# Hidden-layer high/low split in the first MLP stage: engine assignment and activation buffering

A Trainium2 kernel in raw Bass, reviewed for correctness before it was run.

## The reference

~~~python
import numpy as np
import jax
import jax.numpy as jnp
def _softmax(x, axis=-1):
    return jax.nn.softmax(x, axis=axis)
def _gelu(x):
    return jax.nn.gelu(x, approximate=True)
def _silu(x):
    return jax.nn.silu(x)
def _sigmoid(x):
    return jax.nn.sigmoid(x)
def _layernorm(x, axis=-1, eps=1e-05):
    m = jnp.mean(x, axis=axis, keepdims=True)
    v = jnp.var(x, axis=axis, keepdims=True)
    return (x - m) / jnp.sqrt(v + eps)
def _scatter_add(tgt, idx, src, axis=0):
    return tgt.at[idx].add(src)
def _segment_sum(src, seg, n):
    return jax.ops.segment_sum(src, seg, n)
kernel_name = 'mk_vit_tower_d2_tok_img768_r4_90d567'
def setup_inputs(seed: int=0):
    np.random.seed(seed)
    _w = jnp.asarray
    def _rec_inputs():
        import jax
        import jax.numpy as jnp
        _rk = jax.random.key(seed)
        x = -0.000356955 + 1 * jax.random.normal(jax.random.fold_in(_rk, 1), (64, 3, 224, 224), jnp.float32)
        return x
    x = _rec_inputs()
    def _L0_tok_setup():
        import jax, jax.numpy as jnp
        import numpy as np
        C, H, W_IMG = (3, 224, 224)
        NP = 14
        PS = H // NP
        D_IN = C * PS * PS
        D = 192
        SEQ = NP * NP + 1
        B = 128
        def _sinusoidal_pos_embed(seq_len, d):
            i = np.arange(seq_len, dtype=np.float64)[:, None]
            j = np.arange(d, dtype=np.float64)[None, :]
            angle = i / np.power(10000.0, (j - j % 2) / d)
            pe = np.where(j % 2 == 0, np.sin(angle), np.cos(angle))
            return jnp.asarray(pe, dtype=jnp.float32)
        key = jax.random.key(seed)
        kx, kw, kc = jax.random.split(key, 3)
        x = jax.random.normal(kx, (B, C, H, W_IMG), dtype=jnp.float32)
        W = jax.random.normal(kw, (D, D_IN), dtype=jnp.float32) * 0.02
        b = jnp.zeros((D,), dtype=jnp.float32)
        class_token = jax.random.uniform(kc, (1, D), dtype=jnp.float32)
        pos_embed = _sinusoidal_pos_embed(SEQ, D)
        return {'x': x, 'W': W, 'b': b, 'class_token': class_token, 'pos_embed': pos_embed}
    _L0_tok_all = _L0_tok_setup()
    _L0_tok_in = {k: v for k, v in _L0_tok_all.items() if k in ('W', 'b', 'class_token', 'pos_embed')}
    del _L0_tok_all
    def _L0_attn_setup():
        import jax, jax.numpy as jnp
        import numpy as np
        B, N, C = (64, 80, 192)
        NUM_HEADS = 12
        LENS_Z = 64
        SCALE = (C // NUM_HEADS) ** (-0.5)
        key = jax.random.key(seed)
        k1, k2, k3 = jax.random.split(key, 3)
        x = jax.random.normal(k1, (B, N, C), dtype=jnp.float32)
        proj_w = jax.random.normal(k2, (C, C), dtype=jnp.float32) * 0.02
        proj_b = jax.random.normal(k3, (C,), dtype=jnp.float32) * 0.02
        return {'x': x, 'proj_w': proj_w, 'proj_b': proj_b}
    _L0_attn_all = _L0_attn_setup()
    _L0_attn_in = {k: v for k, v in _L0_attn_all.items() if k in ('proj_w', 'proj_b')}
    del _L0_attn_all
    def _L0_ffn_setup():
        import math
        import jax, jax.numpy as jnp
        import numpy as np
        EMBED_CHOICES = [96, 144, 192]
        RATIO_CHOICES = [2, 3, 4]
        E_MAX = 192
        H_MAX = 768
        def new_gelu(x):
            c = math.sqrt(2.0 / math.pi)
            return 0.5 * x * (1.0 + jnp.tanh(c * (x + 0.044715 * x * x * x)))
        def _mixed_coeffs(alpha_e, alpha_r):
            h_idx = jnp.arange(H_MAX)
            d_idx = jnp.arange(E_MAX)
            C0 = jnp.zeros((H_MAX, E_MAX), jnp.float32)
            c0b = jnp.zeros((H_MAX,), jnp.float32)
            C1 = jnp.zeros((E_MAX, H_MAX), jnp.float32)
            c1b = jnp.zeros((E_MAX,), jnp.float32)
            for i, e in enumerate(EMBED_CHOICES):
                m_in = (d_idx < e).astype(jnp.float32)
                for j, r in enumerate(RATIO_CHOICES):
                    a = alpha_e[i] * alpha_r[j]
                    m_out = (h_idx < r * e).astype(jnp.float32)
                    C0 = C0 + a * (m_out[:, None] * m_in[None, :])
                    c0b = c0b + a * m_out
                    C1 = C1 + a * (m_in[:, None] * m_out[None, :])
                    c1b = c1b + a * m_in
            return (C0, c0b, C1, c1b)
        key = jax.random.key(seed)
        ks = jax.random.split(key, 6)
        x = jax.random.normal(ks[0], (8, 512, E_MAX), jnp.float32)
        w_fc = jax.random.normal(ks[1], (H_MAX, E_MAX), jnp.float32) * 0.02
        b_fc = jnp.zeros((H_MAX,), jnp.float32)
        w_proj = jax.random.normal(ks[2], (E_MAX, H_MAX), jnp.float32) * 0.02
        b_proj = jnp.zeros((E_MAX,), jnp.float32)
        alpha_e = jax.nn.softmax(jax.random.normal(ks[3], (3,), jnp.float32))
        alpha_r = jax.nn.softmax(jax.random.normal(ks[4], (3,), jnp.float32))
        return {'x': x, 'w_fc': w_fc, 'b_fc': b_fc, 'w_proj': w_proj, 'b_proj': b_proj, 'alpha_e': alpha_e, 'alpha_r': alpha_r}
    _L0_ffn_all = _L0_ffn_setup()
    _L0_ffn_in = {k: v for k, v in _L0_ffn_all.items() if k in ('w_fc', 'b_fc', 'w_proj', 'b_proj', 'alpha_e', 'alpha_r')}
    del _L0_ffn_all
    def _L1_attn_setup():
        import jax, jax.numpy as jnp
        import numpy as np
        HEADS = 12
        DIM_HEAD = 64
        PATCHES = 196
        DIM = 192
        BATCH = 8
        FRAMES = 16
        TOKENS = FRAMES * PATCHES + 1
        def _mhsa(q, k, v, scale):
            s = jnp.einsum('ghid,ghjd->ghij', q, k) * scale
            a = jax.nn.softmax(s, axis=-1)
            return jnp.einsum('ghij,ghjd->ghid', a, v)
        key = jax.random.key(seed)
        k1, k2, k3 = jax.random.split(key, 3)
        x = jax.random.normal(k1, (BATCH, TOKENS, DIM), dtype=jnp.float32)
        W_qkv = jax.random.normal(k2, (DIM, 3 * HEADS * DIM_HEAD), dtype=jnp.float32) * 0.02
        W_0 = jax.random.normal(k3, (HEADS * DIM_HEAD, DIM), dtype=jnp.float32) * 0.02
        return {'x': x, 'W_qkv': W_qkv, 'W_0': W_0}
    _L1_attn_all = _L1_attn_setup()
    _L1_attn_in = {k: v for k, v in _L1_attn_all.items() if k in ('W_qkv', 'W_0')}
    del _L1_attn_all
    def _L1_ffn_setup():
        import jax, jax.numpy as jnp
        import numpy as np
        QN, QP = (-8, 7)
        def round_pass(x):
            return x + jax.lax.stop_gradient(jnp.round(x) - x)
        def _quant_act(x, alpha_a):
            a = alpha_a.mean()
            return round_pass(jnp.clip(x / a, QN, QP))
        def _quant_w(w, alpha_w):
            return round_pass(jnp.clip(w / alpha_w[:, None], QN, QP))
        key = jax.random.key(seed)
        ks = jax.random.split(key, 9)
        B, S, D, H = (16, 256, 192, 768)
        def unif(k, shape):
            return jax.random.uniform(k, shape, jnp.float32, 0.02, 0.1)
        return {'x0': jax.random.normal(ks[0], (B, S, D), jnp.float32), 'w1': jax.random.normal(ks[1], (H, D), jnp.float32) * 0.02, 'b1': jax.random.normal(ks[2], (H,), jnp.float32) * 0.02, 'alpha_w1': unif(ks[3], (H,)), 'alpha_a1': unif(ks[4], (D,)), 'w2': jax.random.normal(ks[5], (D, H), jnp.float32) * 0.02, 'b2': jax.random.normal(ks[6], (D,), jnp.float32) * 0.02, 'alpha_w2': unif(ks[7], (D,)), 'alpha_a2': unif(ks[8], (H,))}
    _L1_ffn_all = _L1_ffn_setup()
    _L1_ffn_in = {k: v for k, v in _L1_ffn_all.items() if k in ('w1', 'b1', 'alpha_w1', 'alpha_a1', 'w2', 'b2', 'alpha_w2', 'alpha_a2')}
    del _L1_ffn_all
    return {'x': x, 'L0_tok_W': _L0_tok_in['W'], 'L0_tok_b': _L0_tok_in['b'], 'L0_tok_class_token': _L0_tok_in['class_token'], 'L0_tok_pos_embed': _L0_tok_in['pos_embed'], 'L0_attn_proj_w': _L0_attn_in['proj_w'], 'L0_attn_proj_b': _L0_attn_in['proj_b'], 'L0_ffn_w_fc': _L0_ffn_in['w_fc'], 'L0_ffn_b_fc': _L0_ffn_in['b_fc'], 'L0_ffn_w_proj': _L0_ffn_in['w_proj'], 'L0_ffn_b_proj': _L0_ffn_in['b_proj'], 'L0_ffn_alpha_e': _L0_ffn_in['alpha_e'], 'L0_ffn_alpha_r': _L0_ffn_in['alpha_r'], 'L1_attn_W_qkv': _L1_attn_in['W_qkv'], 'L1_attn_W_0': _L1_attn_in['W_0'], 'L1_ffn_w1': _L1_ffn_in['w1'], 'L1_ffn_b1': _L1_ffn_in['b1'], 'L1_ffn_alpha_w1': _L1_ffn_in['alpha_w1'], 'L1_ffn_alpha_a1': _L1_ffn_in['alpha_a1'], 'L1_ffn_w2': _L1_ffn_in['w2'], 'L1_ffn_b2': _L1_ffn_in['b2'], 'L1_ffn_alpha_w2': _L1_ffn_in['alpha_w2'], 'L1_ffn_alpha_a2': _L1_ffn_in['alpha_a2']}
def reference(x, L0_tok_W, L0_tok_b, L0_tok_class_token, L0_tok_pos_embed, L0_attn_proj_w, L0_attn_proj_b, L0_ffn_w_fc, L0_ffn_b_fc, L0_ffn_w_proj, L0_ffn_b_proj, L0_ffn_alpha_e, L0_ffn_alpha_r, L1_attn_W_qkv, L1_attn_W_0, L1_ffn_w1, L1_ffn_b1, L1_ffn_alpha_w1, L1_ffn_alpha_a1, L1_ffn_w2, L1_ffn_b2, L1_ffn_alpha_w2, L1_ffn_alpha_a2):
    import jax
    import jax.numpy as jnp
    def _L0_tok_ref(x, W, b, class_token, pos_embed):
        import jax, jax.numpy as jnp
        import numpy as np
        C, H, W_IMG = (3, 224, 224)
        NP = 14
        PS = H // NP
        D_IN = C * PS * PS
        D = 192
        SEQ = NP * NP + 1
        B = 128
        def _sinusoidal_pos_embed(seq_len, d):
            i = np.arange(seq_len, dtype=np.float64)[:, None]
            j = np.arange(d, dtype=np.float64)[None, :]
            angle = i / np.power(10000.0, (j - j % 2) / d)
            pe = np.where(j % 2 == 0, np.sin(angle), np.cos(angle))
            return jnp.asarray(pe, dtype=jnp.float32)
        n = x.shape[0]
        p = x.reshape(n, C, NP, PS, NP, PS)
        p = p.transpose(0, 2, 4, 1, 3, 5).reshape(n, NP * NP, D_IN)
        tokens = jnp.einsum('npd,hd->nph', p, W) + b
        cls = jnp.broadcast_to(class_token[None], (n, 1, D))
        tokens = jnp.concatenate([cls, tokens], axis=1)
        return tokens + pos_embed[None]
    def _L0_attn_ref(x, proj_w, proj_b):
        import jax, jax.numpy as jnp
        import numpy as np
        B, N, C = (64, 80, 192)
        NUM_HEADS = 12
        LENS_Z = 64
        SCALE = (C // NUM_HEADS) ** (-0.5)
        q = x[:, :LENS_Z]
        k = x[:, LENS_Z:]
        v = k
        attn = jnp.einsum('bqc,bkc->bqk', q, k) * SCALE
        attn = jax.nn.softmax(attn, axis=-1)
        out = jnp.einsum('bqk,bkc->bqc', attn, v)
        out = jnp.transpose(out, (0, 2, 1)).reshape(out.shape[0], -1, C)
        out = out @ proj_w.T + proj_b
        return jnp.concatenate([out, k], axis=1)
    def _L0_ffn_ref(x, w_fc, b_fc, w_proj, b_proj, alpha_e, alpha_r):
        import math
        import jax, jax.numpy as jnp
        import numpy as np
        EMBED_CHOICES = [96, 144, 192]
        RATIO_CHOICES = [2, 3, 4]
        E_MAX = 192
        H_MAX = 768
        def new_gelu(x):
            c = math.sqrt(2.0 / math.pi)
            return 0.5 * x * (1.0 + jnp.tanh(c * (x + 0.044715 * x * x * x)))
        def _mixed_coeffs(alpha_e, alpha_r):
            h_idx = jnp.arange(H_MAX)
            d_idx = jnp.arange(E_MAX)
            C0 = jnp.zeros((H_MAX, E_MAX), jnp.float32)
            c0b = jnp.zeros((H_MAX,), jnp.float32)
            C1 = jnp.zeros((E_MAX, H_MAX), jnp.float32)
            c1b = jnp.zeros((E_MAX,), jnp.float32)
            for i, e in enumerate(EMBED_CHOICES):
                m_in = (d_idx < e).astype(jnp.float32)
                for j, r in enumerate(RATIO_CHOICES):
                    a = alpha_e[i] * alpha_r[j]
                    m_out = (h_idx < r * e).astype(jnp.float32)
                    C0 = C0 + a * (m_out[:, None] * m_in[None, :])
                    c0b = c0b + a * m_out
                    C1 = C1 + a * (m_in[:, None] * m_out[None, :])
                    c1b = c1b + a * m_in
            return (C0, c0b, C1, c1b)
        C0, c0b, C1, c1b = _mixed_coeffs(alpha_e, alpha_r)
        W0 = w_fc * C0
        b0 = b_fc * c0b
        h = jnp.einsum('bte,he->bth', x, W0) + b0
        h = new_gelu(h)
        W1 = w_proj * C1
        b1 = b_proj * c1b
        out = jnp.einsum('bth,eh->bte', h, W1) + b1
        return out
    def _L1_attn_ref(x, W_qkv, W_0):
        import jax, jax.numpy as jnp
        import numpy as np
        HEADS = 12
        DIM_HEAD = 64
        PATCHES = 196
        DIM = 192
        BATCH = 8
        FRAMES = 16
        TOKENS = FRAMES * PATCHES + 1
        def _mhsa(q, k, v, scale):
            s = jnp.einsum('ghid,ghjd->ghij', q, k) * scale
            a = jax.nn.softmax(s, axis=-1)
            return jnp.einsum('ghij,ghjd->ghid', a, v)
        b, t, _ = x.shape
        h, dh, p = (HEADS, DIM_HEAD, PATCHES)
        scale = dh ** (-0.5)
        qkv = x @ W_qkv
        qkv = qkv.reshape(b, t, dh, 3, h)
        q = jnp.transpose(qkv[:, :, :, 0, :], (0, 3, 1, 2))
        k = jnp.transpose(qkv[:, :, :, 1, :], (0, 3, 1, 2))
        v = jnp.transpose(qkv[:, :, :, 2, :], (0, 3, 1, 2))
        cls_q, q3 = (q[:, :, :1], q[:, :, 1:])
        out_cls = _mhsa(cls_q, k, v, scale)
        cls_k, k3 = (k[:, :, :1], k[:, :, 1:])
        cls_v, v3 = (v[:, :, :1], v[:, :, 1:])
        f = (t - 1) // p
        def space_rearrange(z):
            z = z.reshape(b, h, f, p, dh)
            return jnp.transpose(z, (0, 2, 1, 3, 4)).reshape(b * f, h, p, dh)
        q_sep = space_rearrange(q3)
        k_sep = space_rearrange(k3)
        v_sep = space_rearrange(v3)
        cls_k = jnp.repeat(cls_k, f, axis=0)
        cls_v = jnp.repeat(cls_v, f, axis=0)
        kk = jnp.concatenate((cls_k, k_sep), axis=2)
        vv = jnp.concatenate((cls_v, v_sep), axis=2)
        out_sp = _mhsa(q_sep, kk, vv, scale)
        out_sp = out_sp.reshape(b, f, h, p, dh)
        out_sp = jnp.transpose(out_sp, (0, 2, 1, 3, 4)).reshape(b, h, f * p, dh)
        out = jnp.concatenate((out_cls, out_sp), axis=2)
        out = jnp.transpose(out, (0, 2, 1, 3)).reshape(b, t, h * dh)
        return out @ W_0
    def _L1_ffn_ref(x0, w1, b1, alpha_w1, alpha_a1, w2, b2, alpha_w2, alpha_a2):
        import jax, jax.numpy as jnp
        import numpy as np
        QN, QP = (-8, 7)
        def round_pass(x):
            return x + jax.lax.stop_gradient(jnp.round(x) - x)
        def _quant_act(x, alpha_a):
            a = alpha_a.mean()
            return round_pass(jnp.clip(x / a, QN, QP))
        def _quant_w(w, alpha_w):
            return round_pass(jnp.clip(w / alpha_w[:, None], QN, QP))
        xq = _quant_act(x0, alpha_a1)
        wq1 = _quant_w(w1, alpha_w1)
        x1 = jnp.einsum('bsd,hd->bsh', xq, wq1)
        x1 = x1 * alpha_w1 * alpha_a1.mean() + b1
        x1 = jax.nn.gelu(x1, approximate=False)
        x1 = jnp.clip(x1, -10.0, 10.0)
        hq = _quant_act(x1, alpha_a2)
        wq2 = _quant_w(w2, alpha_w2)
        x2 = jnp.einsum('bsh,dh->bsd', hq, wq2)
        x2 = x2 * alpha_w2 * alpha_a2.mean() + b2
        return x2
    h = _L0_tok_ref(x, L0_tok_W, L0_tok_b, L0_tok_class_token, L0_tok_pos_embed)
    h = h + _L0_attn_ref(_layernorm(h, axis=-1), L0_attn_proj_w, L0_attn_proj_b)
    h = h + _L0_ffn_ref(_layernorm(h, axis=-1), L0_ffn_w_fc, L0_ffn_b_fc, L0_ffn_w_proj, L0_ffn_b_proj, L0_ffn_alpha_e, L0_ffn_alpha_r)
    h = h + _L1_attn_ref(_layernorm(h, axis=-1), L1_attn_W_qkv, L1_attn_W_0)
    h = h + _L1_ffn_ref(_layernorm(h, axis=-1), L1_ffn_w1, L1_ffn_b1, L1_ffn_alpha_w1, L1_ffn_alpha_a1, L1_ffn_w2, L1_ffn_b2, L1_ffn_alpha_w2, L1_ffn_alpha_a2)
    return h
_drawn_inputs = setup_inputs
def setup_inputs(seed=0):
    import zlib
    import numpy as np
    out = dict(_drawn_inputs(seed))
    spreads = {'L0_tok_b': (0.0, 0.1), 'L0_ffn_b_fc': (0.0, 0.639), 'L0_ffn_b_proj': (0.0, 0.324)}
    factors = {'L0_tok_class_token': 11.896,
     'L0_attn_proj_b': 7.585,
     'L0_ffn_alpha_e': 2.892,
     'L0_ffn_alpha_r': 7.047,
     'L1_ffn_w1': 23.352,
     'L1_ffn_b1': 64.0,
     'L1_ffn_alpha_w1': 34.672,
     'L1_ffn_w2': 22.912,
     'L1_ffn_b2': 200.0,
     'L1_ffn_alpha_w2': 37.608,
     'L1_ffn_alpha_a2': 200.0,
     'L1_attn_W_qkv': 8.0,
     'L1_attn_W_0': 8.0}
    for name, (base, spread) in spreads.items():
        noise = np.random.default_rng([zlib.crc32(name.encode()), seed]).standard_normal(out[name].shape)
        drawn = base * np.exp(spread * noise) if base else spread * noise
        out[name] = jnp.asarray(drawn.astype(out[name].dtype))
    for name, factor in factors.items():
        out[name] = (out[name] * factor).astype(out[name].dtype)
    return out
~~~

## The kernel before

This version passed the check below.

Parts that the change does not touch are left out, as marked.

~~~python
from contextlib import ExitStack
import concourse.bass as bass
from concourse import mybir
F32 = mybir.dt.float32
F16 = mybir.dt.float16
BF16 = mybir.dt.bfloat16
ALU = mybir.AluOpType
ACT = mybir.ActivationFunctionType
AX = mybir.AxisListType
P = 128
D = 192
KH = 96
LO = D - P
PATCH_K = 6
SEQ = 197
TAIL = SEQ - P
ROWS = (P, TAIL)
COLS = (slice(0, P), slice(P, SEQ))
HID = 768
HC = HID // P
HEADS = 12
DH = 64
PAIRS = HEADS // 2
NQ = 64
NK = SEQ - NQ
NK1 = P - NQ
EPS = 1e-5
ROUND = 12582912.0
PARTS = ((0, 0), (0, 1), (1, 0))
EMBED_CHOICES = (96, 144, 192)
RATIO_CHOICES = (2, 3, 4)
def build(nc, A, out):
    n_img = A["x"].shape[0]
    with ExitStack() as ctx:
        def sb(name, shape, dt=F32):
            return ctx.enter_context(nc.sbuf_tensor(name, shape, dt))
        S = {
# ... lines 38 to 71 left out
def normalise_twice(nc, S, dst, j, rows, i, c):
    h, scalars = S["h"], [S[k][0:rows, bass.ds(j, 1)] for k in ("mean", "rstd")]
    nc.vector.tensor_scalar(dst[:, 0:P], h[0:rows, i, c, 0:P], *scalars, ALU.subtract, ALU.mult)
    twice = h[0:rows, i, c, P:D].unsqueeze(1).to_broadcast([rows, 2, LO])
    return nc.vector.tensor_scalar(dst[:, P:2 * P].rearrange("p (a b) -> p a b", a=2), twice, *scalars, ALU.subtract, ALU.mult)
def stage_tools(nc, ctx):
    def sb(name, shape, dt=F32):
        return ctx.enter_context(nc.sbuf_tensor(name, shape, dt))
    def ps(name, shape, dt=F32):
        return ctx.enter_context(nc.psum_tensor(name, shape, dt))
    def sem(name):
        return ctx.enter_context(nc.semaphore(name))
    return sb, ps, sem
def embed_patches(nc, A, S, n_img):
    h, BUF, RAW_FROM, RAW_SIZE = S["h"], 4, 16, 48 * 2 * D
    with ExitStack() as ctx:
        sb, ps, sem = stage_tools(nc, ctx)
        if n_img * 2 * D >= RAW_FROM * 2 * D + RAW_SIZE:
            free = h[:].rearrange("p i c d -> p (i c d)")[:, RAW_FROM * 2 * D:]
        else:
            free = sb("raw_weights", [P, RAW_SIZE])[:]
        used = [0]
# ... lines 94 to 149 left out
        def rounds(eng, fn, between=()):
            peeled = max(1, len(between))
            for g in range(peeled):
                if g < n_img // BUF:
                    for b in range(BUF):
                        fn(g, b)
                if g < len(between) and between[g]:
                    between[g]()
            if n_img > BUF * peeled:
# ... lines 159 to 161 left out
        with nc.Block() as block:
# ... lines 163 to 182 left out
            def _(pool):
# ... lines 184 to 186 left out
                def low_parts(g, b):
                    pool.wait_ge(patch_hi[b], g + 1)
                    p = parts[b]
                    nc.gpsimd.tensor_tensor(p[:, 1, :, 0:SEQ], patches[b][:], p[:, 0, :, 0:SEQ], ALU.subtract).then_inc(patch_split[b], 1)
                rounds(pool, low_parts)
            @block.scalar
            def _(act):
                def copy(dst, src):
                    return nc.scalar.activation(dst, src, ACT.Copy)
                def high_parts(g, b):
                    act.wait_ge(loaded[b], 16 * (g + 1))
# ... lines 198 to 214 left out
            def _(pe):
                def multiply(g, b):
                    pe.wait_ge(patch_split[b], g + 1)
                    pe.wait_ge(taken[b], g)
                    for c in range(2):
                        for k in range(PATCH_K):
                            for n, (pa, pb) in enumerate(PARTS):
                                last = nc.tensor.matmul(tokens[b][0:ROWS[c], c * D:(c + 1) * D], parts[b][:, pa, k, COLS[c]],
                                                        tok_w[:, pb, k, :], start=(k == 0 and n == 0), stop=(k == PATCH_K - 1 and n == 2))
                    last.then_inc(made[b], 1)
                def turn_weights():
# ... lines 226 to 238 left out
            def _(dve):
# ... lines 240 to 277 left out
                def take_turned_weights():
                    dve.wait_ge(weights_hi, 1)
                    v.tensor_tensor(S["fc"][:, 1], r_fc[:], S["fc"][:, 0], ALU.subtract)
                    dve.wait_ge(turned, 1)
                    for n in range(3):
                        hi, lo = (S["fp"][:, part, 2 * n:2 * n + 2, :] for part in range(2))
                        then(v.tensor_copy(hi, bank_t[n][:]))
                        then(v.tensor_tensor(lo, bank_t[n][:], hi, ALU.subtract))
                    dve.wait_ge(bias_col, 1)
                    then(v.tensor_copy(S["fc_bias"][:], bank_b[:]))
# ... lines 288 to 310 left out
                def low_weights():
                    dve.wait_ge(weights_hi, 2)
                    v.tensor_tensor(S["wo"][:, 1], r_wo[:], S["wo"][:, 0], ALU.subtract)
                    v.tensor_tensor(S["pw"][:, 1], r_pw[:], S["pw"][:, 0], ALU.subtract)
                    then(v.tensor_tensor(S["wqkv"][:, 1], r_qkv[:], S["wqkv"][:, 0], ALU.subtract))
                v.memset(S["stats"][:], 0.0)
                v.memset(g[:], 0.0)
                v.memset(c1b[:], 0.0)
                then(v.memset(one[:], 1.0))
                dve.wait_ge(tok_hi, 1)
                v.tensor_tensor(tok_w[:, 1], r_tok[:], tok_w[:, 0], ALU.subtract).then_inc(tok_split, 1)
                dve.wait_ge(tok_loaded, 16 * len(tok_loads))
                v.tensor_tensor(posb[:, 0, :], posb[:, 0, :], cls_b[:, 0, :], ALU.add)
# ... lines 324 to 326 left out
def norm_tables(nc, sb, sem, S, tag):
# ... lines 328 to 330 left out
    VARIANCE = 7
# ... lines 332 to 334 left out
    def vector(dve):
# ... lines 336 to 342 left out
        then(v.tensor_scalar(mean[:], mean[:], 0.5, None, ALU.mult))
        then(v.tensor_tensor(tmp[0][:], st[:, :, 1], st[:, :, 4], ALU.subtract))
        then(v.scalar_tensor_tensor(out=tmp[0][:], in0=tmp[0][:], scalar=half / 2, in1=tmp[0][:], op0=ALU.mult, op1=ALU.mult))
        then(v.tensor_tensor(tmp[1][:], st[:, :, 2], st[:, :, 5], ALU.add))
# ... lines 347 to 359 left out
def pipeline(eng, turns, order):
# ... lines 361 to 366 left out
    end = turns - (1 + deepest) // 2
    for t in range(-deepest, 2 if end > 0 else 0):
        peeled(t)
    if end > 1:
# ... lines 371 to 376 left out
def attention_0(nc, S, n_img):
    h, mean, rstd = S["h"], S["mean"], S["rstd"]
    turns = n_img // 4
    SP = SEQ + 1
    SCALE = float(16) ** -0.5
    with ExitStack() as ctx:
# ... lines 383 to 410 left out
        with nc.Block() as block:
            @block.vector
            def _(dve):
                v = nc.vector
                norm_v(dve)
                def normalise(u, b):
                    dve.wait_ge(keys_added[b], u)
                    for m in range(2):
                        i = image(u, b, m)
                        for c in range(2):
                            last = v.tensor_scalar(xn[b][0:ROWS[c], m, c, :], h[0:ROWS[c], i, c, :],
                                                   mean[0:ROWS[c], bass.ds(2 * i + c, 1)], rstd[0:ROWS[c], bass.ds(2 * i + c, 1)],
                                                   ALU.subtract, ALU.mult)
                    last.then_inc(xn_made[b], 1)
                def split_x(u, b):
                    dve.wait_ge(xn_hi[b], u + 1)
                    for c in range(2):
                        last = v.tensor_tensor(xs[b][0:ROWS[c], 1, :, c, :], xn[b][0:ROWS[c], :, c, :],
                                               xs[b][0:ROWS[c], 0, :, c, :], ALU.subtract)
                    last.then_inc(xn_split[b], 1)
                def maximum(u, b):
# ... lines 432 to 435 left out
                def split_probabilities(u, b):
                    dve.wait_ge(exp_made[b], u + 1)
                    v.reciprocal(rinv[b][:], rsum[b][:]).then_inc(sum_inverted[b], 1)
                    dve.wait_ge(pr_hi[b], u + 1)
                    v.tensor_tensor(prs[b][:, 1, :], pr[b][:], prs[b][:, 0, :], ALU.subtract).then_inc(pr_split[b], 1)
                def take_turned_p(u, b):
                    dve.wait_ge(turned_p[b], u + 1)
                    v.tensor_copy(pt[b][NK1:P, :, 0:P], bank_p[NK1:P, :, 0:P])
                    v.tensor_copy(pt[b][0:TAIL, :, P:2 * P], bank_p[0:TAIL, :, P:2 * P]).then_inc(pt_done[b], 1)
                def split_o(u, b):
                    dve.wait_ge(o_hi[b], u + 1)
                    for m in range(2):
                        own, other = (slice(k * NQ, (k + 1) * NQ) for k in (m, 1 - m))
                        last = v.scalar_tensor_tensor(out=o[b][other, :, m], in0=bank_o[own, 0:D].rearrange("p (r j) -> p j r", j=3),
                                                      scalar=rinv[b][own, 0:1], in1=o[b][own, :, m], op0=ALU.mult, op1=ALU.subtract)
                    last.then_inc(o_split[b], 1)
                def finish(u, b):
# ... lines 453 to 483 left out
            def _(act):
                norm_s(act)
                def split_x(u, b):
                    act.wait_ge(xn_made[b], u + 1)
                    act.wait_ge(mixed[b], u)
                    for c in range(2):
                        last = nc.scalar.activation(xs[b][0:ROWS[c], 0, :, c, :], xn[b][0:ROWS[c], :, c, :], ACT.Copy)
                    last.then_inc(xn_hi[b], 1)
                def take_turned_x(u, b):
                    act.wait_ge(turned_x[b], u + 1)
                    for part in range(2):
                        last = nc.scalar.activation(xt[b][:, part, :, :, 0:SEQ], bank_x[part][:, :, :, 0:SEQ], ACT.Copy)
                    last.then_inc(xt_taken[b], 1)
                def exponentials(u, b):
                    act.wait_ge(max_made[b], u + 1)
                    nc.scalar.activation(pr[b][:], bank_s[:, 0:NK], ACT.Exp, bias=nmx[b][:, 0:1], scale=SCALE,
                                         accum_out=rsum[b][:, 0:1]).then_inc(exp_made[b], 1)
                    act.wait_ge(exp_made[b], u + 1)
                    nc.scalar.activation(prs[b][:, 0, :], pr[b][:], ACT.Copy).then_inc(pr_hi[b], 1)
                def scale_o(u, b):
                    act.wait_ge(mixed[b], u + 1)
                    act.wait_ge(sum_inverted[b], u + 1)
                    for m in range(2):
                        own = slice(m * NQ, (m + 1) * NQ)
                        last = nc.scalar.activation(o[b][own, :, m], bank_o[own, 0:D].rearrange("p (r j) -> p j r", j=3), ACT.Copy,
                                                    scale=rinv[b][own, 0:1])
                    last.then_inc(o_hi[b], 1)
                pipeline(act, turns, [(scale_o, 0), (split_x, 2), (exponentials, 1), (take_turned_x, 2)])
            @block.tensor
            def _(pe):
                t = nc.tensor
                def turn_x(u, b):
                    pe.wait_ge(xn_split[b], u + 1)
                    pe.wait_ge(xt_taken[1 - b], u + b)
                    for part in range(2):
                        for m in range(2):
                            for c in range(2):
                                for k in range(2):
                                    last = t.transpose(bank_x[part][:, k, m, COLS[c]], xs[b][0:ROWS[c], part, m, c, k * KH:(k + 1) * KH],
                                                       S["ident16"][0:ROWS[c], 0:ROWS[c]])
                    last.then_inc(turned_x[b], 1)
                def score(u, b):
                    pe.wait_ge(xt_taken[b], u + 1)
                    pe.wait_ge(exp_made[1 - b], u + b)
                    for k in range(2):
                        for n, (pa, pb) in enumerate(PARTS):
                            for m in range(2):
                                last = t.matmul(bank_s[m * NQ:(m + 1) * NQ, 0:NK], xt[b][:, pa, k, m, 0:NQ], xt[b][:, pb, k, m, NQ:SEQ],
                                                start=(k == 0 and n == 0), stop=(k == 1 and n == 2))
                    last.then_inc(scored[b], 1)
                def turn_p(u, b):
                    pe.wait_ge(pr_split[b], u + 1)
                    pe.wait_ge(pt_done[1 - b], u + b)
                    for part in range(2):
                        t.transpose(bank_p[0:TAIL, part, P:2 * P], prs[b][:, part, NK1:NK], S["ident16"][:])
                        last = t.transpose(bank_p[NK1:P, part, 0:P], prs[b][:, part, 0:NK1], S["ident16"][:])
                    last.then_inc(turned_p[b], 1)
                def mix(u, b):
                    pe.wait_ge(pt_done[b], u + 1)
                    pe.wait_ge(o_split[1 - b], u + b)
                    for m in range(2):
                        for n, (pa, pb) in enumerate(PARTS):
                            t.matmul(bank_o[m * NQ:(m + 1) * NQ, 0:D], pt[b][0:TAIL, pa, P + m * NQ:P + (m + 1) * NQ],
                                     xs[b][0:TAIL, pb, m, 1, :], start=(n == 0), stop=False)
                        for n, (pa, pb) in enumerate(PARTS):
                            last = t.matmul(bank_o[m * NQ:(m + 1) * NQ, 0:D], pt[b][NK1:P, pa, m * NQ:(m + 1) * NQ],
                                            xs[b][NK1:P, pb, m, 0, :], start=False, stop=(n == 2))
                    last.then_inc(mixed[b], 1)
                def project(u, b):
                    pe.wait_ge(scored[b], 1)
                    pe.wait_ge(o_split[b], u + 1)
                    pe.wait_ge(h_done[1 - b], u + b)
                    for j in range(3):
                        for part in range(2):
                            last = t.matmul(bank_r[:, 0:D], o[b][:, j].rearrange("p m r -> p (m r)"), S["pw"][:, part, j, :],
                                            start=(j == 0 and part == 0), stop=(j == 2 and part == 1))
                    last.then_inc(projected[b], 1)
                pipeline(pe, turns, [(mix, 0), (score, 1), (project, 0), (turn_p, 1), (turn_x, 2)])
def mlp_0(nc, S, n_img):
    h, mean, rstd = S["h"], S["mean"], S["rstd"]
    turns = n_img // 4
    PAIR = 2 * SEQ
    with ExitStack() as ctx:
        sb, ps, sem = stage_tools(nc, ctx)
        xn = [sb(f"m_xn{b}", [P, 2, 2, 2 * P]) for b in range(2)]
        xt = [sb(f"m_xt{b}", [P, 3, PAIR], F16) for b in range(2)]
        act_out = [sb(f"m_act{r}", [P, PAIR]) for r in range(2)]
        hid = [sb(f"m_hid{b}", [P, 2, HC, PAIR], F16) for b in range(2)]
        bank_x = [ps(f"m_bank_x{k}", [P, 512]) for k in range(2)]
        bank_h = [ps(f"m_bank_h{r}", [P, 512]) for r in range(4)]
        bank_y = [ps(f"m_bank_y{m}", [P, 512]) for m in range(2)]
        two = lambda name: [sem(f"m_{name}{b}") for b in range(2)]
        xn_made, turned, xt_hi, xt_split, made_y, h_done, bias_added = (
            two("xn_made"), two("turned"), two("xt_hi"), two("xt_split"), two("made_y"), two("h_done"), two("bias_added"))
        fc_made, gelu_made, hid_hi, hid_split = sem("m_fc_made"), sem("m_gelu_made"), sem("m_hid_hi"), sem("m_hid_split")
        norm_v, norm_s = norm_tables(nc, sb, sem, S, "n1")
        def image(u, b, m):
            return 4 * u + 2 * b + m
        def chunks_before(u, b):
            return (2 * u + b) * HC
        with nc.Block() as block:
            @block.vector
            def _(dve):
                v = nc.vector
                norm_v(dve)
                def normalise(u, b):
                    for m in range(2):
                        i = image(u, b, m)
                        for c in range(2):
                            last = normalise_twice(nc, S, xn[b][0:ROWS[c], m, c], 2 * i + c, ROWS[c], i, c)
                    last.then_inc(xn_made[b], 1)
                def split_x(u, b):
                    dve.wait_ge(xt_hi[b], u + 1)
                    v.tensor_tensor(xt[b][:, 2, :], bank_x[0][:, 0:PAIR], xt[b][:, 0, :], ALU.subtract)
                    last = v.tensor_tensor(xt[b][LO:P, 1, :], bank_x[1][LO:P, 0:PAIR], xt[b][LO:P, 1, :], ALU.subtract)
                    last.then_inc(xt_split[b], 1)
                def split_hidden(u, b):
                    for f in range(HC):
                        n = chunks_before(u, b) + f + 1
                        dve.wait_ge(gelu_made, n)
                        v.tensor_copy(hid[b][:, 0, f, :], act_out[f % 2][:]).then_inc(hid_hi, 1)
                        dve.wait_ge(hid_hi, n)
                        v.tensor_tensor(hid[b][:, 1, f, :], act_out[f % 2][:], hid[b][:, 0, f, :], ALU.subtract)\
                            .then_inc(hid_split, 1)
                def finish(u, b):
                    dve.wait_ge(made_y[b], u + 1)
                    dve.wait_ge(bias_added[b], u + 1)
                    for m in range(2):
                        i = image(u, b, m)
                        for c in range(2):
                            last = v.tensor_tensor(h[0:ROWS[c], i, c, :], bank_y[m][0:ROWS[c], c * D:(c + 1) * D],
                                                   h[0:ROWS[c], i, c, :], ALU.add)
                    last.then_inc(h_done[b], 1)
                    dve.wait_ge(h_done[b], u + 1)
                    for m in range(2):
                        i = image(u, b, m)
                        for c in range(2):
                            v.bn_stats(S["stats"][0:ROWS[c], 2 * i + c, :], h[0:ROWS[c], i, c, :])
                pipeline(dve, turns, [(normalise, 2), (split_hidden, 1), (split_x, 2), (finish, 0)])
            @block.gpsimd
            def _(pool):
                def add_bias(u, b):
                    pool.wait_ge(xn_made[b], u + 1)
                    for m in range(2):
                        i = image(u, b, m)
                        for c in range(2):
                            last = nc.gpsimd.tensor_tensor(h[0:ROWS[c], i, c, :], h[0:ROWS[c], i, c, :],
                                                           S["fp_bias"][0:ROWS[c], :], ALU.add)
                    last.then_inc(bias_added[b], 1)
                pipeline(pool, turns, [(add_bias, 2)])
            @block.scalar
            def _(act):
                norm_s(act)
                def split_x(u, b):
                    act.wait_ge(turned[b], u + 1)
                    for k in range(2):
                        last = nc.scalar.activation(xt[b][:, k, :], bank_x[k][:, 0:PAIR], ACT.Copy)
                    last.then_inc(xt_hi[b], 1)
                def gelu(u, b):
                    for f in range(HC):
                        n = chunks_before(u, b) + f
                        act.wait_ge(fc_made, n + 1)
                        if f >= 2:
                            act.wait_ge(hid_split, n - 1)
                        else:
                            act.wait_ge(hid_split, chunks_before(u, b))
                        nc.scalar.activation(act_out[f % 2][:], bank_h[(2 * b + f) % 4][:, 0:PAIR], ACT.Gelu_apprx_tanh,
                                             bias=S["fc_bias"][:, f:f + 1]).then_inc(gelu_made, 1)
                pipeline(act, turns, [(gelu, 1), (split_x, 2)])
            @block.tensor
            def _(pe):
                t = nc.tensor
                def turn_x(u, b):
                    pe.wait_ge(xn_made[b], u + 1)
                    pe.wait_ge(xt_split[1 - b], u + b)
                    for m in range(2):
                        for c in range(2):
                            lo, x = m * SEQ + c * P, xn[b][0:ROWS[c], m, c, :]
                            t.transpose(bank_x[0][:, lo:lo + ROWS[c]], x[:, 0:P], S["ident"][0:ROWS[c], 0:ROWS[c]])
                            last = t.transpose(bank_x[1][:, lo:lo + ROWS[c]], x[:, P:2 * P], S["ident"][0:ROWS[c], 0:ROWS[c]])
                    last.then_inc(turned[b], 1)
                def up(u, b):
                    pe.wait_ge(xt_split[b], u + 1)
                    for f in range(HC):
                        n = chunks_before(u, b) + f
                        if not (isinstance(n, int) and n < 4):
                            pe.wait_ge(gelu_made, n - 3)
                        for j, (w, x) in enumerate(stacked_products(S["fc"], xt[b])):
                            last = t.matmul(bank_h[(2 * b + f) % 4][:, 0:PAIR], w[:, f * P:(f + 1) * P], x,
                                            start=(j == 0), stop=(j == 4))
                        last.then_inc(fc_made, 1)
                def down(u, b):
                    pe.wait_ge(hid_split, chunks_before(u, b) + HC)
                    pe.wait_ge(h_done[1 - b], u + b)
                    for m in range(2):
                        for c in range(2):
                            lo = m * SEQ + c * P
                            for f in range(HC):
                                for j, (pa, pb) in enumerate(PARTS):
                                    last = t.matmul(bank_y[m][0:ROWS[c], c * D:(c + 1) * D], hid[b][:, pa, f, lo:lo + ROWS[c]],
                                                    S["fp"][:, pb, f, :], start=(f == 0 and j == 0), stop=(f == HC - 1 and j == 2))
                    last.then_inc(made_y[b], 1)
                pipeline(pe, turns, [(up, 1), (turn_x, 2), (down, 0)])
def attention_1(nc, S, n_img):
    h = S["h"]
    SCALE = float(DH) ** -0.5
    VH = 2 * D
    PE_ORDER = ("s0 t4^ v3 m3^ x'  s1 t5^ q0' m4^ q1'  s2 t0 q2' m5^ q3'  "
                "s3 t1 q4' m0 w^  s4 t2 q5' m1 v0'  s5 t3 v1' m2 v2'").split()
    ACT_ORDER = ("t4^ v3 e0 x'  o1^ t5^ q0' e1 q1'  t0 q2' e2 q3'  "
                 "o2^ t1 q4' e3  t2 q5' e4 v0'  o0 t3 v1' e5 v2'").split()
    DVE_ORDER = ("m0 t4^ n' r0 v3 x'  m1 o1^ t5^ r1 q0' q1'  m2 t0 r2 q2' q3'  "
                 "m3 o2^ t1 r3 q4' w^  m4 t2 r4 q5' v0'  m5 o0 t3 r5 v1' v2'").split()
    JOB_BANK = {"v3": 2, "x'": 3, "q0'": 2, "q1'": 3, "q2'": 2, "q3'": 3, "q4'": 2, "w^": 3, "q5'": 2, "v0'": 3, "v1'": 2, "v2'": 3}
    MODES = {"before": lambda s: s.endswith("'"), "first": lambda s: not s.endswith("^"), "body": lambda s: True,
             "last": lambda s: not s.endswith("'"), "after": lambda s: s.endswith("^")}
    SHIFT = {"'": 1, "^": -1}
    def jobs(mode, bank, rounds):
        return [(s, rounds + SHIFT.get(s[-1], 0)) for s in PE_ORDER if MODES[mode](s) and JOB_BANK.get(s) == bank]
    def job_before(s, mode):
        modes = list(MODES)
        earlier = {"before": [], "body": ["body"]}.get(mode, modes[:modes.index(mode)][-1:])
        line = [x for m in earlier for x in jobs(m, JOB_BANK[s], -1)] + jobs(mode, JOB_BANK[s], 0)
        me = line.index((s, SHIFT.get(s[-1], 0)))
        return (line[me - 1][0], line[me - 1][1] - line[me][1]) if me else None
    with ExitStack() as ctx:
        sb, ps, sem = stage_tools(nc, ctx)
        xn = sb("b_xn", [P, 2, 2 * P])
        xt = sb("b_xt", [P, 3, SEQ], F16)
        qk = sb("b_qk", [P, 2, 2, PAIRS, SEQ], F16)
        kst = sb("b_kst", [P, 2, PAIRS, SEQ], F16)
        qst = sb("b_qst", [P, 2, 2, PAIRS, SEQ], F16)
        val = [sb(f"b_val{r}", [P, 2, 2, HID], F16) for r in range(2)]
        pr = [sb(f"b_pr{r}", [P, 2, 2, SEQ]) for r in range(3)]
        pt = [sb(f"b_pt{r}", [P, 2, 2, 2 * SEQ], F16) for r in range(2)]
        ot = sb("b_ot", [P, 2, PAIRS, SEQ], F16)
        mx = [sb(f"b_mx{r}", [P, 2, 2]) for r in range(2)]
        nmx = [sb(f"b_nmx{r}", [P, 2, 2]) for r in range(2)]
        rsum = [sb(f"b_rsum{r}", [P, 2, 2]) for r in range(2)]
# ... lines 723 to 727 left out
        STACK = 16 * 8
# ... lines 729 to 736 left out
        def made(s, img):
            kind, n = s[0], (int(s[1]) if s[1:2].isdigit() else 0)
            return {"x": (x_ready, img + 1), "q": (q_ready, PAIRS * img + n + 1), "v": (v_ready, 4 * img + n + 1),
                    "w": (w_ready, img + 1)}[kind]
        def left(s, img):
            kind, n = s[0], (int(s[1]) if s[1:2].isdigit() else 0)
            return {"x": (xt_split, img + 1), "q": (qk_split, PAIRS * img + n + 1), "v": (v_split, 4 * img + n + 1),
                    "w": (h_updated, img + 1)}[kind]
        def run(eng, order, step):
            def rounds(i, mode, parity):
                for s in order:
                    if MODES[mode](s):
                        shift = SHIFT.get(s[-1], 0)
                        n = int(s[1]) if s[1:2].isdigit() else 0
                        step(s, s[0], n, i, i + shift, mode, (parity + shift) % 2)
            rounds(-1, "before", 1)
# ... lines 753 to 759 left out
        with nc.Block() as block:
            @block.tensor
            def _(pe):
                t = nc.tensor
                def step(s, kind, n, i, img, mode, odd):
# ... lines 765 to 805 left out
                    elif kind == "m":
                        pe.wait_ge(pt_split, PAIRS * img + n + 1)
                        if n in (0, 3):
                            pe.wait_ge(v_split, 4 * img + (2 if n == 0 else 4))
                        if n % 2 == 0 and (mode != "first" or n == 4):
                            pe.wait_ge(ot_split, 3 * img + n // 2 - 1)
                        b, lo = (odd + n // 2) % 2, (n % 2) * SEQ
                        for kc in range(2):
                            for j, (pa, pb) in enumerate(PARTS):
                                for e in range(2):
                                    head = 2 * n + e
                                    last = t.matmul(bank_o[e * DH:(e + 1) * DH, b, lo:lo + SEQ],
                                                    val[odd][0:ROWS[kc], pa, kc, head * DH:(head + 1) * DH],
                                                    pt[n % 2][0:ROWS[kc], pb, kc, e * SEQ:(e + 1) * SEQ],
                                                    start=(kc == 0 and j == 0), stop=(kc == 1 and j == 2))
                        if n % 2 == 1:
                            last.then_inc(o_ready, 1)
                    elif kind == "w":
                        pe.wait_ge(ot_split, 3 * (img + 1))
                        for c in range(2):
                            for f in range(PAIRS):
                                for j, (pa, pb) in enumerate(PARTS):
                                    last = t.matmul(out[0:ROWS[c], c * D:(c + 1) * D], ot[:, pa, f, COLS[c]], S["wo"][:, pb, f, :],
                                                    start=(f == 0 and j == 0), stop=(f == PAIRS - 1 and j == 2))
                        last.then_inc(job_made, 1)
                run(pe, PE_ORDER, step)
            @block.scalar
            def _(act):
                norm_s(act)
                def copy(dst, src):
                    return nc.scalar.activation(dst, src, ACT.Copy)
                def step(s, kind, n, i, img, mode, odd):
                    if s in JOB_BANK:
# ... lines 839 to 842 left out
                    elif kind == "q":
                        if n % 3 == 0 and mode != "before":
                            act.wait_ge(stacked[n // 3], STACK * img)
                        copy(qk[:, 0, :, n], banks[:, k, 0:2 * SEQ].rearrange("p (g t) -> p g t", g=2)).then_inc(qk_hi, 1)
# ... lines 847 to 861 left out
                    elif kind == "o":
                        act.wait_ge(o_ready, 3 * img + n + 1)
                        if n == 0 and mode != "first":
                            act.wait_ge(*made("w", img - 1))
                        copy(ot[:, 0, 2 * n:2 * n + 2, :], bank_o[:, (odd + n) % 2, 0:2 * SEQ].rearrange("p (f t) -> p f t", f=2)).then_inc(ot_hi, 1)
                run(act, ACT_ORDER, step)
            @block.vector
            def _(dve):
# ... lines 870 to 876 left out
                def low(dst, src, high):
                    return v.tensor_tensor(dst, src, high, ALU.subtract)
                def step(s, kind, n, i, img, mode, odd):
                    if s in JOB_BANK:
# ... lines 881 to 929 left out
            def _(sp):
                def step(s, kind, a, i, img, mode, odd):
                    if a == 0:
                        sp.wait_ge(qk_split, PAIRS * img + 3)
                    else:
                        sp.wait_ge(v_split, 4 * img + 2)
                    pairs = slice(3 * a, 3 * a + 3)
# ... lines 937 to 953 left out
def mlp_1(nc, S, out, n_img):
    h, mean, rstd = S["h"], S["mean"], S["rstd"]
    turns = n_img // 4
    PAIR = 2 * SEQ
    SP = SEQ + 1
    with ExitStack() as ctx:
# ... lines 960 to 962 left out
        xt = [sb(f"z_xt{b}", [KH, 2, 2, SEQ], BF16) for b in range(2)]
        act_out = [sb(f"z_act{r}", [P, PAIR]) for r in range(4)]
        hid = [sb(f"z_hid{b}", [P, HC, PAIR], BF16) for b in range(2)]
        res = [sb(f"z_res{b}", [P, 2, 2, D]) for b in range(2)]
        bank_x = ps("z_bank_x", [KH, 2, 2, 256], BF16)
        bank_h = [ps(f"z_bank_h{r}", [P, 512]) for r in range(4)]
        bank_y = ps("z_bank_y", [P, 2, 512])
        two = lambda name: [sem(f"z_{name}{b}") for b in range(2)]
        xn_made, quantised, turned, xt_done, bias_added, made_y, scaled, h_done, stored = (
            two("xn_made"), two("quantised"), two("turned"), two("xt_done"), two("bias_added"),
            two("made_y"), two("scaled"), two("h_done"), two("stored"))
        fc_made, gelu_made, over_a2, rounded, hid_done = map(sem, ("z_fc_made", "z_gelu_made", "z_over_a2", "z_rounded", "z_hid_done"))
        scaled_rstd = sem("z_scaled_rstd")
        norm_v, norm_s = norm_tables(nc, sb, sem, S, "n3")
        def image(u, b, m):
            return 4 * u + 2 * b + m
        def chunks_before(u, b):
            return (2 * u + b) * HC
        LAG = 2
        with nc.Block() as block:
            @block.vector
            def _(dve):
# ... lines 985 to 988 left out
                def quantise(u, b):
                    dve.wait_ge(quantised[b], u)
                    for m in range(2):
                        i = image(u, b, m)
                        for c in range(2):
                            last = v.tensor_scalar(xn[b][0:ROWS[c], m, c, :], h[0:ROWS[c], i, c, :],
                                                   mean[0:ROWS[c], bass.ds(2 * i + c, 1)], rstd[0:ROWS[c], bass.ds(2 * i + c, 1)],
                                                   ALU.subtract, ALU.mult)
                    last.then_inc(xn_made[b], 1)
                    dve.wait_ge(xn_made[b], u + 1)
# ... lines 999 to 1006 left out
                def quantise_chunk(u, b, f):
                    n = chunks_before(u, b) + f
                    if f < HC:
                        a = act_out[f % 4][:]
                        dve.wait_ge(gelu_made, n + 1)
                        v.tensor_scalar(a, a, S["inv_a2"][:, 0:1], ROUND, ALU.mult, ALU.add).then_inc(over_a2, 1)
                    if f >= 1:
                        a = hid[b][:, f - 1, :]
                        dve.wait_ge(rounded, n)
                        v.tensor_scalar(a, a, S["q_hi"][:, 0:1], S["q_lo"][:, 0:1], ALU.min, ALU.max).then_inc(hid_done, 1)
# ... lines 1017 to 1057 left out
            def _(act):
                norm_s(act)
                def gelu(u, b):
                    for f in range(HC + LAG):
                        n = chunks_before(u, b) + f
                        if f < HC:
                            act.wait_ge(fc_made, n + 1)
                            act.wait_ge(rounded, n - 3 if f >= 4 else chunks_before(u, b))
                            nc.scalar.activation(act_out[f % 4][:], bank_h[(2 * b + f) % 4][:, 0:PAIR], ACT.Gelu,
                                                 bias=S["q1_bias"][:, f:f + 1], scale=S["q1_scale"][:, f:f + 1]).then_inc(gelu_made, 1)
                        if f >= LAG:
                            act.wait_ge(over_a2, n - LAG + 1)
                            nc.scalar.activation(hid[b][:, f - LAG, :], act_out[(f - LAG) % 4][:], ACT.Copy, bias=-ROUND).then_inc(rounded, 1)
                pipeline(act, turns, [(gelu, 1)])
            @block.tensor
            def _(pe):
# ... lines 1074 to 1083 left out
                def up(u, b):
                    pe.wait_ge(xt_done[b], u + 1)
                    for f in range(HC):
                        n = chunks_before(u, b) + f
                        if not (isinstance(n, int) and n < 4):
                            pe.wait_ge(gelu_made, n - 3)
                        for k in range(2):
                            last = t.matmul(bank_h[(2 * b + f) % 4][:, 0:PAIR], S["q1"][:, k, f * P:(f + 1) * P],
                                            xt[b][:, k].rearrange("p m t -> p (m t)"), start=(k == 0), stop=(k == 1))
                        last.then_inc(fc_made, 1)
                def down(u, b):
                    pe.wait_ge(hid_done, chunks_before(u, b) + HC)
                    pe.wait_ge(scaled[1 - b], u + b)
                    for m in range(2):
                        for c in range(2):
                            lo = m * SEQ + c * P
                            for f in range(HC):
                                last = t.matmul(bank_y[0:ROWS[c], m, c * D:(c + 1) * D], hid[b][:, f, lo:lo + ROWS[c]],
                                                S["q2"][:, f, :], start=(f == 0), stop=(f == HC - 1))
                    last.then_inc(made_y[b], 1)
# ... lines 1104 to 1149 left out
def kernel(**inputs):
# ... lines 1151 to 1155 left out
    for name, a in laid_out(inputs).items():
        a = np.ascontiguousarray(a)
        arrays[f"in_{name}"] = a
        A[name] = nc.dram_tensor(f"in_{name}", a.shape, mybir.dt.from_np(a.dtype), kind="ExternalInput").ap()
    n = A["x"].shape[0]
    out = nc.dram_tensor("out_0", (n, SEQ, D), F32, kind="ExternalOutput").ap()
# ... lines 1162 to 1165 left out
~~~

## The change

The first MLP splits each GELU output chunk into a high and a low fp16 part before the down projection. The change moves the rounding to the high part from the Vector engine to the Scalar engine, leaving the Vector engine only the subtraction for the low part. The fp32 GELU buffers grow from two to four, so the Scalar engine can run further ahead. Its rounding copy trails the next GELU by one chunk, so its wait on its own result is usually already met.

~~~diff
--- before.py
+++ after.py
@@ -566,9 +566,9 @@
     with ExitStack() as ctx:
         sb, ps, sem = stage_tools(nc, ctx)
         xn = [sb(f"m_xn{b}", [P, 2, 2, 2 * P]) for b in range(2)]
         xt = [sb(f"m_xt{b}", [P, 3, PAIR], F16) for b in range(2)]
-        act_out = [sb(f"m_act{r}", [P, PAIR]) for r in range(2)]
+        act_out = [sb(f"m_act{r}", [P, PAIR]) for r in range(4)]
         hid = [sb(f"m_hid{b}", [P, 2, HC, PAIR], F16) for b in range(2)]
         bank_x = [ps(f"m_bank_x{k}", [P, 512]) for k in range(2)]
         bank_h = [ps(f"m_bank_h{r}", [P, 512]) for r in range(4)]
         bank_y = [ps(f"m_bank_y{m}", [P, 512]) for m in range(2)]
@@ -599,12 +599,10 @@
                     last.then_inc(xt_split[b], 1)
                 def split_hidden(u, b):
                     for f in range(HC):
                         n = chunks_before(u, b) + f + 1
-                        dve.wait_ge(gelu_made, n)
-                        v.tensor_copy(hid[b][:, 0, f, :], act_out[f % 2][:]).then_inc(hid_hi, 1)
                         dve.wait_ge(hid_hi, n)
-                        v.tensor_tensor(hid[b][:, 1, f, :], act_out[f % 2][:], hid[b][:, 0, f, :], ALU.subtract)\
+                        v.tensor_tensor(hid[b][:, 1, f, :], act_out[(2 * b + f) % 4][:], hid[b][:, 0, f, :], ALU.subtract)\
                             .then_inc(hid_split, 1)
                 def finish(u, b):
                     dve.wait_ge(made_y[b], u + 1)
                     dve.wait_ge(bias_added[b], u + 1)
@@ -638,18 +636,22 @@
                     act.wait_ge(turned[b], u + 1)
                     for k in range(2):
                         last = nc.scalar.activation(xt[b][:, k, :], bank_x[k][:, 0:PAIR], ACT.Copy)
                     last.then_inc(xt_hi[b], 1)
+                def high_hidden(u, b, f):
+                    act.wait_ge(gelu_made, chunks_before(u, b) + f + 1)
+                    nc.scalar.activation(hid[b][:, 0, f, :], act_out[(2 * b + f) % 4][:], ACT.Copy).then_inc(hid_hi, 1)
                 def gelu(u, b):
                     for f in range(HC):
                         n = chunks_before(u, b) + f
                         act.wait_ge(fc_made, n + 1)
-                        if f >= 2:
-                            act.wait_ge(hid_split, n - 1)
-                        else:
-                            act.wait_ge(hid_split, chunks_before(u, b))
-                        nc.scalar.activation(act_out[f % 2][:], bank_h[(2 * b + f) % 4][:, 0:PAIR], ACT.Gelu_apprx_tanh,
+                        if not (isinstance(n, int) and n < 4):
+                            act.wait_ge(hid_split, n - 3)
+                        nc.scalar.activation(act_out[(2 * b + f) % 4][:], bank_h[(2 * b + f) % 4][:, 0:PAIR], ACT.Gelu_apprx_tanh,
                                              bias=S["fc_bias"][:, f:f + 1]).then_inc(gelu_made, 1)
+                        if f >= 1:
+                            high_hidden(u, b, f - 1)
+                    high_hidden(u, b, HC - 1)
                 pipeline(act, turns, [(gelu, 1), (split_x, 2)])
             @block.tensor
             def _(pe):
                 t = nc.tensor
~~~

## The check

The check is the build for the chip, then a run in the instruction-level simulator with its race detector on. The run must end, and the outputs must be finite and agree with the reference within bounds. The ways it can end:

A. it passes
B. a data race: two accesses to the same memory (SBUF, PSUM or DRAM) that nothing orders, a PSUM bank conflict among them
C. a semaphore race: a wait that different increments can meet, or an increment or clear that is not ordered with a wait and can change what the wait sees
D. deadlock or hang: instructions wait on each other for ever, whether the build finds the cycle, the simulator stops, or the run times out
E. NaN or inf turns up in an output or on the way
F. wrong values: finite, but they differ from the reference by more than the check allows
G. a read of memory that was never written or still holds another tile's data, or an access out of bounds
H. the build refuses the kernel: no space, an operand or instruction that the hardware rules do not allow, or a check of the builder such as low-precision accumulation
I. the chip stops the program with an error

## The review, before the run

`HC` is 6 and `chunks_before` is `(2u+b)*6`, so the global chunk number is n = 12u+6b+f. Its residue mod 4 is `(2*b+f) % 4`. The slot index therefore rotates through 0..3 without a jump at unit boundaries: unit 0 ends on slot 1 and unit 1 starts on slot 2.

**`act_out` reuse.** Chunk n overwrites the slot of chunk n-4. Its readers are the Scalar copy and the Vector subtraction. `act.wait_ge(hid_split, n - 3)` means chunks 0..n-4 have been subtracted. Each subtraction waited on `hid_hi`, so the copy is covered too. The wait is skipped only for constant n below 4, where the slots are fresh. With a register n, u is at least 1, so n-3 is positive.

**Read after write on Scalar.** `high_hidden(u, b, f)` waits `gelu_made >= chunks_before + f + 1`, the count reached by that chunk's own GELU. It is not left to program order. The tail call `high_hidden(u, b, HC - 1)` covers the sixth chunk, so both `gelu_made` and `hid_hi` rise by 6 per unit.

**`hid[b]` reuse: the place deserving the least trust.** The high half now has a new writer. Previously the Vector engine wrote it after its own `finish`, which had waited on `made_y`. Scalar has no such wait.

Number the half-turns s. Scalar writes unit s+1 in half-turn s, and `down(s-1)` on PE last read that `hid[b]`. The PE order is `[(up, 1), (turn_x, 2), (down, 0)]`, so `down(s-1)` in half-turn s-1 precedes `up(s+1)` in half-turn s. The first copy of unit s+1 follows GELU chunk 1, which waited on `fc_made` from `up(s+1)`. The Trainium skill's TensorE page says matmuls start and end in program order, so that increment implies `down(s-1)` has finished reading. The unchanged reuse of `xt[b]` by Scalar `split_x` already rests on PE order in the same way. The Vector read of the older high half is covered by `hid_split`.

**`hid` forward path.** Vector waits `hid_hi >= n`, with n already one past the chunk, before reading both operands. `hid_hi` also implies the GELU has completed, so dropping Vector's `gelu_made` wait loses nothing. PE `down` waits `hid_split >= chunks_before + HC`, which carries the Scalar write transitively. The low half stays ordered by `finish` as before.

**PSUM.** `bank_h` slot n%4 is rewritten after `gelu_made >= n-3`, which still counts only GELUs. The new copy touches SBUF only. The eight banks are unchanged.

**Deadlock.**
- GELU chunk 4 needs the subtraction of chunk 0 in the same unit. Its copy is issued right after GELU 1, so the one-chunk lag fits inside four slots.
- Chunks 0..3 need chunks 2..5 of the previous unit, whose copies Scalar has already issued.
- Before `split_hidden(s+1)`, Vector may sit in `finish(s-1)`. That needs `down(s-1)`, hence `turn_x(s+1)` and the complete split of unit s-1. None of these needs a later Scalar step.
- In half-turn 0, `gelu(1)` chunk 4 is n=10 and needs `hid_split` 7. Vector supplies it in half-turn 0 before `split_x(2)`.

**Semaphores.** `gelu_made` and `hid_hi` each have Scalar as sole incrementer, and `hid_split` has Vector. With 64 images each ends at 192.

**Space.** Two more buffers cost 2 × 394 × 4 = 3152 bytes per partition. The stage's listed buffers come to about 38 KB. The visible buffers of `attention_1` alone are near 60 KB beside the same persistent tensors, and that stage already fits.

**Types and numerics.** Scalar `Copy` from fp32 to fp16 is already used in `split_x`. The low part is computed from the stored high part, so a different rounding would be compensated. Every activation covers all 128 partitions and 394 columns, so no unwritten bytes are read. The register waits resemble those of `mlp_1` on the same engine.

Chances: A 93%, B 3%, C 1%, D 1%, E 0.3%, F 0.7%, G 0.3%, H 0.5%, I 0.2%.

Forecast: A

## The result

The version passed the check. It also gave the right result on a Trainium2 chip.

## An earlier try

An earlier version of this change deadlocked:

~~~text
DeadlockException: Deadlock detected!
simulate(): machine quiescent with 25 timeline(s) still parked — deadlock:
  core 0 I-2831: parked on SemWait { wait: SyncWait { sync_type: semaphore, id: 192, ant_name: Some("m_hid_hi"), wait_mode: sem_ge_imm, wait_value: Some(6), wait_reg: None }, receive_overhead_ns: 7 }
  core 0 I-2833: parked on DeviceAcquire { device: Engine { engine: DVE, component: WAIT_STAGE }, role: OTHER, parts: DeviceParts { mask: 65535, mode: 0 } }
  core 0 I-2834: parked on DeviceAcquire { device: Engine { engine: DVE, component: WAIT_STAGE }, role: OTHER, parts: DeviceParts { mask: 65535, mode: 0 } }
  core 0 I-2835: parked on DeviceAcquire { device: Engine { engine: DVE, component: WAIT_STAGE }, role: OTHER, parts: DeviceParts { mask: 65535, mode: 0 } }
  core 0 I-2836: parked on DeviceAcquire { device: Engine { engine: DVE, component: WAIT_STAGE }, role: OTHER, parts: DeviceParts { mask: 65535, mode: 0 } }
  core 0 I-2837: parked on DeviceAcquire { device: Engine { engine: DVE, component: WAIT_STAGE }, role: OTHER, parts: DeviceParts { mask: 65535, mode: 0 } }
[cut]
~~~

From that version to this one:

~~~diff
--- before.py
+++ after.py
@@ -644,22 +644,20 @@
                     for f in range(HC):
                         n = chunks_before(u, b) + f
                         act.wait_ge(fc_made, n + 1)
                         if not (isinstance(n, int) and n < 4):
                             act.wait_ge(hid_split, n - 3)
                         nc.scalar.activation(act_out[(2 * b + f) % 4][:], bank_h[(2 * b + f) % 4][:, 0:PAIR], ACT.Gelu_apprx_tanh,
                                              bias=S["fc_bias"][:, f:f + 1]).then_inc(gelu_made, 1)
                         if f >= 1:
                             high_hidden(u, b, f - 1)
-                        elif not (isinstance(n, int) and n == 0):
-                            high_hidden(u + b - 1, 1 - b, HC - 1)
+                    high_hidden(u, b, HC - 1)
                 pipeline(act, turns, [(gelu, 1), (split_x, 2)])
-                high_hidden(turns - 1, 1, HC - 1)
             @block.tensor
             def _(pe):
                 t = nc.tensor
                 def turn_x(u, b):
                     pe.wait_ge(xn_made[b], u + 1)
                     pe.wait_ge(xt_split[1 - b], u + b)
                     for m in range(2):
                         for c in range(2):
                             lo, x = m * SEQ + c * P, xn[b][0:ROWS[c], m, c, :]
~~~

## Which parts matter

Each of these was run through the same check:

- the change without its part at lines 603 to 606 (from `dve.wait_ge(gelu_made, n)`) of the kernel before: failed with a data race ("RaceCondition: Single-core race (core 0) / WRITE(m_hid0) without proper synchronization with prior op READ(m_hid0) which is DVE instruction #1013, but this WRITE is only synchronized with DVE instructions through #1003. / Prior Instruction I-2823 : DVE TensorTensor wait:S[m_hid_hi]>=1 out=[dt.float16@m_hid0_set+2364:[[4728, 128], [1, 394]]] in=[dt.float32@m_act0_set:[[394, 128], [1, 394]], dt.float16@m_hid0_set:[[4728, 128], [1, 394]]] op=AluOpType.subtract  update:S[m_hid_split]++1")
- the change without its part at lines 646 to 652 (from `if f >= 2:`) of the kernel before: deadlocked ("DeadlockException: Deadlock detected! / simulate(): machine quiescent with 26 timeline(s) still parked — deadlock: /   core 0 I-2821: parked on SemWait { wait: SyncWait { sync_type: semaphore, id: 192, ant_name: Some("m_hid_hi"), wait_mode: sem_ge_imm, wait_value: Some(1), wait_reg: None }, receive_overhead_ns: 7 }")

## Why

**Placement of the sixth copy.** This decides whether the stage runs at all, and the earlier try shows it.

- That version left the copy of a unit's last chunk to the next unit: `high_hidden(u + b - 1, 1 - b, HC - 1)` ran at `f == 0`, behind `act.wait_ge(fc_made, n + 1)` and that unit's first GELU.
- Its trace shows a wait for `m_hid_hi` at 6, with instructions behind it queued on the DVE wait stage. In `split_hidden`, 6 is `n` for unit 0 at `f` = 5.
- In Vector's order `[(normalise, 2), (split_hidden, 1), (split_x, 2), (finish, 0)]`, `split_hidden` of unit 0 stands before `split_x` of unit 1.
- On Scalar, the sixth copy stood after the wait for `fc_made` at 7.
- On PE, the seventh increment comes from `up` of unit 1, behind `pe.wait_ge(xt_split[b], u + 1)`. Vector's `split_x` of unit 1 meets that wait.

So Vector waited for Scalar, Scalar for PE, and PE for a Vector step placed after the stuck one. The passing version issues `high_hidden(u, b, HC - 1)` right after the loop, so it needs only GELU 5 of its own unit. The edit between the two versions is this placement alone.

**One writer of the high half.** With the Vector lines 603 to 606 kept as before, both Vector and Scalar write `hid[b][:, 0, f, :]` and both raise `hid_hi`. The run reports a race against a DVE read waiting on `m_hid_hi` at 1. The output offset 2364 is 6 × 394, so that read is the subtraction of chunk 0. Vector's own copy could meet the wait while Scalar's write of the same bytes was still unordered. In the passing version Scalar alone writes the high half and alone increments `hid_hi`, so `dve.wait_ge(hid_hi, n)` means at least the first n copies are done.

**The copies must be issued.** With lines 646 to 652 kept as before, `high_hidden` is defined but never called. Nothing raises `hid_hi`, and Vector stops at the wait for 1. This run shows that Vector depends on the Scalar copies. It does not test the new GELU waits by themselves.

**Four GELU buffers.** Slot `(2 * b + f) % 4` equals n mod 4, because n = 12u + 6b + f. The wait `act.wait_ge(hid_split, n - 3)` covers chunks up to n-4, the last user of that slot. An index of `f % 4` would break this match. Chunk 6 would take slot 0, last used by chunk 4, while the wait for 3 covers only chunks 0 to 2. That variant was not run, and it need not race: `up` of a unit waits for a `split_x` that Vector places after the whole of the previous unit's `split_hidden`, so `fc_made` may order the reuse anyway.

**GELU before the copy on Scalar.** `act.wait_ge(gelu_made, chunks_before(u, b) + f + 1)` names that chunk's own GELU. A version without it was not run.

**Reuse of `hid[b]`.** Scalar has no direct wait on `made_y`. The order comes through PE: `down` of unit s-1 precedes `up` of unit s+1, whose `fc_made` increments precede the copies. The race detector accepted it, but no run isolates this link.

**Not settled.** The inside of `pipeline` is partly left out. Reading its offsets as unit lags agrees with the 6 in the trace, but the rest of that trace is cut. No run isolates the buffer count or the numerics of the fp16 rounding on Scalar.

## On a chip

One point to check for a chip is whether a Scalar instruction sees what the one before it wrote: the Trainium skill's VectorE page reports stale same-engine reads on trn2 without a semaphore, including a ScalarE accumulator output used as the next operation's scale. Here the code places the `gelu_made` wait between GELU and copy, and the version gave the right result on a Trainium2 chip.

## The review in hindsight

The forecast was right. The point that decided it is the tail call, which the review names: "covers the sixth chunk". It also underlies "Chunks 0..3 need chunks 2..5 of the previous unit, whose copies Scalar has already issued", though that step concerns the `hid_split` waits. The earlier try, where the sixth copy stood behind the next unit's wait for `fc_made`, deadlocked.

The review gave the tail call as a matter of counts and did not spell out the cycle it prevents: `hid_hi` at 6, `fc_made` at 7, `xt_split[1]`, then `split_x` behind `split_hidden` on Vector. Its list for `finish(s-1)` also left out `up(s)`, which stands before `turn_x(s+1)` and `down(s-1)` on PE. That step needs the first two GELUs of unit s, and those need subtractions of unit s-1. `split_hidden(s-1)` stands before `finish(s-1)` on Vector, so the conclusion holds, but the list was not complete.

The `hid[b]` reuse it trusted least was argued through PE order and raised no race. The sole-incrementer count for `hid_hi` matches the run in which two engines wrote the high half and a race was reported.

## What to carry to other kernels

When a step of a pipelined loop is moved to another engine and made to trail, check the last item of each unit: if its trailing step waits behind the next unit's first input, follow that input back through every engine to see whether it needs the consumer still waiting. Drain the trail inside the unit where such a cycle exists. When a write moves between engines, remove the old writer together with its increments, since a partial count that two engines raise in no fixed order no longer tells the reader which write has finished.
